# A change to a kernel

A Trainium2 kernel in raw Bass. Each change is traced through the code before it is run; then its result is given, and at the end why.

## The inputs

From the reference program:

~~~python
kernel_name = 'mk_gnn_preln_d2_gnn_r32_8db48f'
~~~

The reference program's inputs, by name, type and shape:

~~~text
x: float32 [625, 512]
src: int32 [10000]
dst: int32 [10000]
edge_type_3: int32 [10000]
node_type_3: int32 [625]
L0_gnn_W_rel: float32 [3, 512, 512]
L0_gnn_b_rel: float32 [3, 512]
L0_gnn_W_self: float32 [3, 512, 512]
L0_gnn_b_self: float32 [3, 512]
L1_gnn_W_qkv: float32 [1536, 512]
L1_gnn_b_qkv: float32 [1536]
L1_gnn_W_ff: float32 [512, 512]
L1_gnn_b_ff: float32 [512]
~~~

## The kernel

This version passes the check below. Parts that the changes do not touch are left out, as marked.

~~~python
from contextlib import ExitStack
import concourse.bass as bass
from concourse import mybir
F32 = mybir.dt.float32
F32R = mybir.dt.float32r
F16 = mybir.dt.float16
F8 = mybir.dt.float8e4
I32 = mybir.dt.int32
ALU = mybir.AluOpType
ACT = mybir.ActivationFunctionType
AX = mybir.AxisListType
P = 128
# ... lines 13 to 15 left out
def gnn_kernel(nc, x_d, src_d, dst_d, etype_d, ntype_d, wrel_d, brel_d, wself_d, bself_d,
               wqkv_d, bqkv_d, wff_d, bff_d, out_d):
    N, D = x_d.shape
    E = src_d.shape[0]
    R = wrel_d.shape[0]
    T = wself_d.shape[0]
    DK = 64
    H = D // DK
    KD = D // P
    NT = -(-N // P)
    NP = NT * P
    LAST = N - (NT - 1) * P
    EC = -(-E // P)
    ETAIL = E - (EC - 1) * P
    WIN = 32
    NW = NP // WIN
    G = 6
# ... lines 33 to 38 stand in the diff
            return ctx.enter_context(nc.sbuf_tensor(name, shape, dt))
        def sem(name):
            return ctx.enter_context(nc.semaphore(name))
        xs = sb("xs", [P, NT, D], F32)
        ident = sb("ident", [P, P], F32)
        ident16 = sb("ident16", [P, P], F16)
        b0 = sb("b0", [R + T, D], F32)
# ... lines 46 to 49 left out
        edge_keys = sb("edge_keys", [P, 2, 96], F32)
        ntype_i = sb("ntype_i", [NT, P], I32)
        ntype_f = sb("ntype_f", [NT, P], F32)
        type_mask = sb("type_mask", [P, NT, T], F32)
        mask6 = sb("mask6", [P, NT, R + T], F16)
        sel6 = sb("sel6", [P, R, R + T], F16)
        cnt6 = sb("cnt6", [R + T, NP], F32)
        bqkv_r = sb("bqkv_r", [3 * KD, P], F32)
        bqk = sb("bqk", [P, 2 * KD], F32)
# ... lines 59 to 62 left out
        win_c = sb("win_c", [NW, 4], F32)
        bounds = sb("bounds", [1, 3, 32], I32)
        bounds_f = sb("bounds_f", [1, 4, 32], F32)
# ... lines 66 to 71 stand in the diff
        denom = sb("denom", [P, NT, H], F32)
        recip = sb("recip", [P, 2, H], F32)
        norm = sb("norm", [P, 2, H], F32)
        Z_BYTES = 2 * KD * NP * 4
        W_BYTES = 2 * KD * D * 4
        RAW_BYTES = KD * D * 4
# ... lines 78 to 80 left out
        def place(name, offset, shape, dt):
            t = nc.alloc_sbuf_tensor_at(name, shape, dt, offset=arena0 + offset)
            return t
        o_z1, o_z0 = 0, Z_BYTES
        o_w = 2 * Z_BYTES
        o_raw = o_w + 2 * W_BYTES
        o_r4 = o_raw + 2 * RAW_BYTES + 2048
        o_ss = o_r4 + 4 * 4 * D * 2 * 4
        hT = place("hT", o_z1, [P, 2, KD, NP], F32R)
        zT = [place("zT_even", o_z0, [P, 2, KD, NP], F32R), place("zT_odd", o_z1, [P, 2, KD, NP], F32R)]
        h2T = place("h2T", o_z1, [P, 2, KD, NP], F32R)
        w_hl = [place(f"w_hl{i}", o_w + i * W_BYTES, [P, 2, KD, D], F32R) for i in range(2)]
        raw = [place(f"raw{i}", o_raw + i * RAW_BYTES, [P, KD, D], F32) for i in range(2)]
# ... lines 94 to 105 stand in the diff
        q_st = place("q_st", o_z0, [P, H, NP], F32R)
        k_hi = place("k_hi", o_z0 + 20480, [P, H, NP], F32R)
# ... lines 108 to 119 stand in the diff
        s_nodes = sem("s_nodes")
        s_x = sem("s_x")
        s_bias = sem("s_bias")
        s_raw = [sem("s_raw0"), sem("s_raw1")]
# ... lines 124 to 136 stand in the diff
        s_wlo = sem("s_wlo")
        s_unit = sem("s_unit")
        s_uhi = sem("s_uhi")
        s_ufree = sem("s_ufree")
        s_gemm = sem("s_gemm")
        s_acc = sem("s_acc")
        s_mc = sem("s_mc")
        s_ln = sem("s_ln")
        s_h16lo = sem("s_h16lo")
        s_mask = sem("s_mask")
        s_qk = sem("s_qk")
# ... lines 148 to 151 left out
        s_exp = sem("s_exp")
        s_tr = sem("s_tr")
# ... lines 154 to 162 left out
        s_ff = sem("s_ff")
        s_xb = sem("s_xb")
# ... lines 165 to 218 stand in the diff
            sp.wait_ge(s_fill, 3)
            for k, arr in enumerate((dst_d, etype_d, src_d)):
                k = (1, 2, 0)[k]
                sp.dma_start(edges_i[0:EC - 1, k, :],
                             arr[0:(EC - 1) * P].rearrange("(c p) -> c p", p=P)).then_inc(s_edges, 16)
                sp.dma_start(edges_i[EC - 1:EC, k, 0:ETAIL],
# ... lines 225 to 231 stand in the diff
                    w = wself_d[q].rearrange("(k p) n -> p k n", p=P)
                elif q < NWT:
# ... lines 234 to 246 left out
        def _(pool):
# ... lines 248 to 266 left out
            nc.gpsimd.tensor_copy(ident16[:], ident[:]).then_inc(s_fill, 1)
            nc.gpsimd.memset(sel6[:], 0.0).then_inc(s_fill, 1)
            nc.gpsimd.memset(mask6[:], 0.0).then_inc(s_fill, 1)
            nc.gpsimd.memset(eps_c[:], EPS).then_inc(s_fill, 1)
# ... lines 271 to 280 stand in the diff
                pool.wait_ge(s_ln, n + 1)
# ... lines 282 to 294 stand in the diff
                        pool.wait_ge(s_kcl, 2 * a + hh)
                    nc.gpsimd.tensor_copy(k_lo[other:other + 64, 2 * a + hh, :],
                                          k_lo[me:me + 64, 2 * a + hh, :].bitcast(F32)).then_inc(s_kcl, 1)
# ... lines 298 to 304 left out
        def _(act):
# ... lines 306 to 313 left out
            act.dma_start(b0[0:R, :], brel_d).then_inc(s_bias, 16)
            act.dma_start(b0[R:R + T, :], bself_d).then_inc(s_bias, 16)
            act.dma_start(bqkv_r[:], bqkv_d.rearrange("(o p) -> o p", p=P)).then_inc(s_bias, 16)
            act.dma_start(bv_rows[:], bqkv_d[2 * D:3 * D].partition_broadcast(P)).then_inc(s_bias, 16)
# ... lines 318 to 327 stand in the diff
                nc.scalar.activation(rstd[:, layer, t0:t1, 0], mv[:, layer, t0:t1, 1], ACT.Sqrt,
                                     bias=eps_c[:]).then_inc(s_std, 1)
            def store_window(w):
                act.wait_ge(s_win, w + 1)
                nc.scalar.activation(adjT[:, :, :, w * WIN:(w + 1) * WIN],
                                     banks[:, w % 2, 0:NT * R * WIN].rearrange("p (t r i) -> p t r i", t=NT, r=R),
                                     ACT.Copy).then_inc(s_adj, 1)
# ... lines 335 to 343 stand in the diff
                    return
                act.wait_ge(s_unit, number[u] + 1)
                if kind == "hT":
                    it = u[1]
                    ins = nc.scalar.activation(hT[:, 0, :, it * P:(it + 1) * P],
                                               bank(u).rearrange("p (k i) -> p k i", k=KD), ACT.Relu)
                elif kind == "h2T":
                    it = u[1]
                    ins = nc.scalar.activation(h2T[:, 0, :, it * P:(it + 1) * P],
                                               bank(u).rearrange("p (k i) -> p k i", k=KD), ACT.Relu)
                elif kind == "z":
                    _, r, dt, half = u
                    ins = nc.scalar.activation(zT[r % 2][:, 0, dt, half * HALF:(half + 1) * HALF],
                                               bank(u)[:, 0:HALF], ACT.Copy)
                elif kind == "wt":
                    _, g, kt = u
                    if u == ("wt", 0, 0):
                        act.wait_ge(s_mask, len(m_units))
                    to = wqkvT[:, 0, kt, g * D:(g + 1) * D] if g < 3 else wffT[:, 0, kt, :]
# ... lines 363 to 390 stand in the diff
                    if n_ln >= 2:
                        act.wait_ge(s_mask, n_ln - 1)
# ... lines 393 to 401 left out
                unit_part(u)
                if u[0] == "k" and u[2] == 1:
# ... lines 404 to 410 stand in the diff
            for step in attention:
                kind, n = step
# ... lines 413 to 421 stand in the diff
                    act.wait_ge(s_tr, n + 1)
                    if 4 * n + 3 >= NT * H:
                        act.wait_ge(s_pv, (4 * n + 3 - NT * H) // (2 * NT) + 1)
# ... lines 425 to 439 left out
        def _(dve):
            links = [0]
            def chain(ins):
                links[0] += 1
                ins.then_inc(s_chain, 1)
                dve.wait_ge(s_chain, links[0])
            dve.wait_ge(s_edges, 96)
            dve.wait_ge(s_fill, 11)
            nc.vector.tensor_reduce(chunk_mm[:, 0:1], edges_i[:, 1, :], AX.X, ALU.min).then_inc(s_keys, 1)
            nc.vector.tensor_reduce(chunk_mm[:, 1:2], edges_i[:, 1, :], AX.X, ALU.max).then_inc(s_keys, 1)
            nc.vector.tensor_copy(edges_f[:, 0, :], edges_i[:, 0, :]).then_inc(s_keys, 1)
            nc.vector.scalar_tensor_tensor(out=edges_f[:, 1, :], in0=edges_i[:, 2, :], scalar=float(NP),
# ... lines 452 to 457 stand in the diff
            chain(nc.vector.tensor_scalar(cover[:, 0, :], low, win_iota[:, 1:2], None, ALU.is_lt))
            chain(nc.vector.scalar_tensor_tensor(out=cover[:, 1, :], in0=high, scalar=win_iota[:, 0:1],
                                                 in1=cover[:, 0, :], op0=ALU.is_ge, op1=ALU.mult))
            chain(nc.vector.tensor_tensor_reduce(cover[:, 2, :], cover[:, 1, :], c_iota[:, 0, :], 1.0, 0.0,
                                                 ALU.mult, ALU.max, win_c[:, 1:2]))
# ... lines 463 to 469 stand in the diff
            chain(nc.vector.scalar_tensor_tensor(out=bounds_f[:, 2, 0:NW], in0=bounds_f[:, 0, 0:NW], scalar=1.0,
# ... lines 471 to 474 left out
            nc.vector.tensor_copy(bounds[:, 0, 0:NW], bounds_f[:, 0, 0:NW]).then_inc(s_keys, 1)
# ... lines 476 to 523 stand in the diff
                    nc.vector.tensor_tensor(
# ... lines 525 to 528 left out
            def unit_part(u):
# ... lines 530 to 534 left out
                if kind in ("hT", "h2T"):
                    it = u[1]
                    to = hT if kind == "hT" else h2T
# ... lines 538 to 540 left out
                    ).then_inc(s_ufree, 1)
                elif kind == "self":
                    _, t, it = u
                    m = type_mask[:, it, t:t + 1]
                    if t == 0:
                        nc.vector.tensor_scalar(self_sum[:, it, :], b, m, None, ALU.mult).then_inc(s_ufree, 1)
                    else:
                        dve.wait_ge(s_ufree, number[("self", t - 1, it)] + 1)
                        nc.vector.scalar_tensor_tensor(out=self_sum[:, it, :], in0=b, scalar=m,
                                                       in1=self_sum[:, it, :], op0=ALU.mult, op1=ALU.add
                                                       ).then_inc(s_ufree, 1)
                elif kind == "cnt":
                    half = u[1]
# ... lines 554 to 580 left out
                elif kind == "q":
                    nc.vector.engine_nop().then_inc(s_ufree, 1)
                    if u[2] == 1:
                        split_q(u[1])
                else:
                    nc.vector.engine_nop().then_inc(s_ufree, 1)
                    if u[2] == 1:
                        split_k(u[1])
            def h16_lo(it):
                dve.wait_ge(s_h16hi, it + 1)
                nc.vector.scalar_tensor_tensor(out=h16[:, 1, it, :], in0=self_sum[:, it, :], scalar=0.0,
# ... lines 592 to 628 stand in the diff
                    chain(nc.vector.tensor_tensor(self_sum[:, it, :], banks[:, it, :], self_sum[:, it, :],
# ... lines 630 to 640 left out
            for step in attention:
                kind, n = step
                if kind == "smax":
# ... lines 644 to 654 stand in the diff
                    dve.wait_ge(s_tr, n + 1)
                    if 4 * n + 3 >= NT * H:
                        dve.wait_ge(s_pv, (4 * n + 3 - NT * H) // (2 * NT) + 1)
# ... lines 658 to 683 left out
        def _(pe):
            mm = nc.tensor.matmul
            PASSES = ((0, 0), (0, 1), (1, 0))
            pe.wait_ge(s_fill, 7)
            pe.wait_ge(s_keys, 2)
            for k in range(2):
# ... lines 690 to 724 stand in the diff
                turn(w, True)
# ... lines 726 to 728 left out
                mm(banks[:, w % 2, 500:501], ident16[:], ident16[:, 0:1], start=False, stop=True,
                   skip_group_check=True).then_inc(s_win, 1)
# ... lines 731 to 733 left out
            def unit(u):
                kind = u[0]
                take_bank(u)
                b = bank(u)
# ... lines 738 to 755 stand in the diff
                    cols = slice(half * HALF, (half + 1) * HALF)
# ... lines 757 to 763 stand in the diff
                        if a < z:
                            mm(b[0:R + T, a - half * HALF:z - half * HALF], mask6[:, it, :],
                               ident16[:, a - it * P:z - it * P], start=(a == half * HALF), stop=False,
                               skip_group_check=True)
# ... lines 768 to 808 left out
                elif kind == "wt":
                    _, g, kt = u
                    q = NWT + g
                    pe.wait_ge(s_raw[q % 2], 16 * (q // 2 + 1))
                    for o in range(4):
                        ins = nc.tensor.transpose(b[:, o * P:(o + 1) * P], raw[q % 2][:, o, kt * P:(kt + 1) * P],
                                                  ident[:])
# ... lines 816 to 822 stand in the diff
                        for pw, ph in PASSES:
# ... lines 824 to 831 left out
            def gemm(to, lhs, it, weights, c0, cn, start=True):
                n = 0
                for kt in range(KD):
                    for pl, pw in PASSES:
                        ins = mm(to, lhs[:, pl, kt, it * P:(it + 1) * P], weights[:, pw, kt, c0:c0 + cn],
                                 start=(start and n == 0), stop=(n == 3 * KD - 1), skip_group_check=True)
                        n += 1
# ... lines 839 to 863 stand in the diff
                if kind == "score":
# ... lines 865 to 877 left out
                elif kind == "turn":
# ... lines 879 to 881 left out
                    for jt in range(NT):
                        s = n * NT + jt
                        f = s // 4
# ... lines 885 to 891 stand in the diff
                    it, a = divmod(n, KD)
# ... lines 893 to 925 left out
def load_bounds(eng, nc, bounds, row, nw, last):
    _, values = nc.values_load_multi_w_load_instructions(
        bounds[0:1, row, 0:nw], engines=(eng.engine,), min_val=0, max_val=last,
        skip_runtime_bounds_check_because="the vector engine clamped them")
    return values
INPUTS = ["x", "src", "dst", "edge_type_3", "node_type_3", "L0_gnn_W_rel", "L0_gnn_b_rel", "L0_gnn_W_self",
          "L0_gnn_b_self", "L1_gnn_W_qkv", "L1_gnn_b_qkv", "L1_gnn_W_ff", "L1_gnn_b_ff"]
def kernel(**inputs):
# ... lines 934 to 938 left out
    for name in INPUTS:
        a = np.ascontiguousarray(inputs[name])
        arrays[f"in_{name}_dram"] = a
        args.append(nc.dram_tensor(f"in_{name}_dram", a.shape, mybir.dt.from_np(a.dtype), kind="ExternalInput").ap())
    shape = inputs["x"].shape
    args.append(nc.dram_tensor("out_0_dram", shape, F32, kind="ExternalOutput").ap())
# ... lines 945 to 947 left out
~~~

## The check

Each version is built for the chip and then run in the instruction-level simulator with its race detector on. The run must end, and the outputs must be finite and agree with the reference within bounds. A version can fail by a data race, a semaphore race, a deadlock, NaN or inf, wrong values, a read of memory that it has not written, or a refusal by the build. The simulator fills memory that was never written with NaN and refuses most reads of bytes that still belong to an earlier tile. The race detector takes semaphore waits and drains, with what follows from them, as order. Queue order serves between TensorE's matmuls and transposes, except in the row-tile case below; on another engine it does not order a compute instruction's write after an earlier compute instruction's read, whatever the distance. It also counts as data races, when nothing orders them, two engines on one PSUM bank and 32-partition quadrant, reads included; two matmuls from different row tiles of one tiling mode into one bank and quadrant; and two Pool instructions in which different Q7 cores both read or both write the same 16 partitions, the cores being counted from each operand's start partition. A wait on an engine's compute instruction covers its earlier compute instructions. Most reads of SBUF or PSUM bytes last written under another tensor's name are refused, padding included.

## Change 1, to the kernel above

~~~diff
--- before.py
+++ after.py
@@ -33,6 +33,7 @@
     HALF = NP // 2
     NWT = R + T
     SCALE = float(DK) ** -0.5
+    NS, NPR = 3, 6
     assert (N, D, E, R, T) == (625, 512, 10000, 3, 3)
     with ExitStack() as ctx:
         def sb(name, shape, dt):
@@ -66,6 +67,7 @@
         stats = sb("stats", [P, NT, 6], F32)
         mv = sb("mv", [P, 2, NT, 2], F32)
         rstd = sb("rstd", [P, 2, NT, 2], F32)
+        shift0 = sb("shift0", [P, NT], F32)
         eps_c = sb("eps_c", [P, 1], F32)
         mask_add = sb("mask_add", [P, NT, NP], F32)
         neg_max = sb("neg_max", [P, NT, H], F32)
@@ -94,12 +96,12 @@
         h16 = place("h16", o_r4, [P, 2, NT, D], F16)
         adjT = place("adjT", o_r4 + 10240, [P, NT, R, NP], F16)
         adjT_res = place("adjT_res", o_r4 + 29440, [P, NT, R, NP], F8)
-        src_hot = place("src_hot", o_r4 + 39040, [P, G, NP], F16)
-        dst_hot = place("dst_hot", o_r4 + 46720, [P, G, R, WIN], F16)
-        iota = place("iota", o_r4 + 47872, [P, R, NP], F16)
-        mcount = place("mcount", o_r4 + 51712, [P, 2, 512], F32)
-        edges_f = place("edges_f", o_r4 + 51712, [EC, 2, P], F32)
-        mlog = place("mlog", o_r4 + 55808, [P, 2, 512], F32)
+        src_hot = place("src_hot", o_r4 + 39040, [P, 2, G, NP], F16)
+        dst_hot = place("dst_hot", o_r4 + 54400, [P, 2, G, R * WIN], F16)
+        iota = place("iota", o_r4 + 56704, [P, R, NP], F16)
+        mcount = place("mcount", o_r4 + 39040, [P, 2, 512], F32)
+        edges_f = place("edges_f", o_r4 + 60544, [EC, 2, P], F32)
+        mlog = place("mlog", o_r4 + 43136, [P, 2, 512], F32)
         self_sum = place("self_sum", o_ss, [P, NT, D], F32)
         wqkvT = place("wqkvT", o_r4, [P, 2, KD, 3 * D], F32R)
         wffT = place("wffT", o_r4 + 49152, [P, 2, KD, D], F32R)
@@ -108,12 +110,12 @@
         k_lo = place("k_lo", o_z0 + 40960, [P, H, NP], F32R)
         v_sb = place("v_sb", o_z0 + 61440, [P, NT, D], F32)
         qk_f = place("qk_f", o_ss, [P, 2, NP], F32)
-        s_sb = place("s_sb", o_r4, [P, 2, NP], F32)
-        p_sb = place("p_sb", o_r4 + 5120, [P, 4, NP], F32)
-        pT = place("pT", o_r4 + 15360, [P, NT * H, P], F32)
-        msg_f = place("msg_f", o_r4 + 35840, [P, KD, P], F32)
-        r_sb = place("r_sb", o_r4 + 37888, [P, KD, P], F32)
-        msgT = place("msgT", o_r4 + 39936, [P, 2, 2, KD, P], F32R)
+        s_sb = place("s_sb", o_r4, [P, NS, NP], F32)
+        p_sb = place("p_sb", o_r4 + 7680, [P, NPR, NP], F32)
+        pT = place("pT", o_z1, [P, NT * H, P], F32)
+        msg_f = place("msg_f", o_r4 + 23040, [P, KD, P], F32)
+        r_sb = place("r_sb", o_r4 + 25088, [P, KD, P], F32)
+        msgT = place("msgT", o_r4 + 27136, [P, 2, 2, KD, P], F32R)
         banks = ctx.enter_context(nc.psum_tensor("banks", [P, 8, 512], F32))
         s_fill = sem("s_fill")
         s_edges = sem("s_edges")
@@ -124,13 +126,16 @@
         s_keys = sem("s_keys")
         s_prep = sem("s_prep")
         s_chain = sem("s_chain")
-        s_hot = sem("s_hot")
-        s_slot = sem("s_slot")
+        s_src = [sem("s_src0"), sem("s_src1")]
+        s_dst = [sem("s_dst0"), sem("s_dst1")]
+        s_slot = [sem("s_slot0"), sem("s_slot1")]
         s_win = sem("s_win")
         s_adj = sem("s_adj")
         s_res = sem("s_res")
         s_var = sem("s_var")
+        s_norm0 = sem("s_norm0")
         s_std = sem("s_std")
+        s_y0 = sem("s_y0")
         s_y = sem("s_y")
         s_h16hi = sem("s_h16hi")
         s_whi = sem("s_whi")
@@ -165,54 +170,62 @@
         s_x1 = sem("s_x1")
         s_fin = sem("s_fin")
         s_out = [sem("s_out0"), sem("s_out1")]
-        units = []
-        side = []
-        for it in range(NT):
-            units.append(("hT", it, 0))
-        for t in range(T):
-            for it in range(NT):
-                units.append(("self", t, it))
-        assert len(units) == NW
-        n_side = len(units)
-        units += [("cnt", half, 0) for half in range(2)]
+        side = {w: [] for w in range(NW)}
+        side[1] = [("hT", 0, 0), ("hT", 1, 0)]
+        side[2] = [("hT", 2, 0), ("hT", 3, 0)]
+        side[3] = [("hT", 4, 0), ("self", 0, 0)]
+        for n in range(1, T * NT):
+            side[3 + n].append(("self", n // NT, n % NT))
         def z_units(r):
             return [("z", r, dt, half) for dt in range(KD) for half in range(2)]
-        units += z_units(0) + z_units(1) + [("gemm", 0)] + z_units(2) + [("gemm", 1)]
-        units += [("m", it, part) for it in range(NT) for part in range(2)]
-        units += [("wt", g, kt) for g in range(3) for kt in range(KD)]
-        units += [("gemm", 2), ("ln", 0), ("ln", 1), ("wt", 3, 0), ("wt", 3, 1), ("h2T", 0, 0), ("ln", 2),
-                  ("wt", 3, 2), ("wt", 3, 3), ("h2T", 1, 0), ("ln", 3), ("v", 0, 0), ("h2T", 2, 0), ("ln", 4),
-                  ("v", 1, 0), ("h2T", 3, 0), ("v", 2, 0), ("h2T", 4, 0), ("v", 3, 0), ("v", 4, 0)]
-        units += [("q", a, half) for a in range(KD) for half in range(2)]
-        units += [("k", a, half) for a in range(KD) for half in range(2)]
-        schedule = units
-        ring = [u for u in units if u[0] not in ("gemm", "ln")]
+        schedule = [("cnt", half, 0) for half in range(2)] + z_units(0) + z_units(1)
+        for it in range(NT):
+            schedule += [("gemm", 0, it), ("m", it, 0), ("m", it, 1)]
+        schedule += z_units(2)
+        wt_units = [("wt", g, kt) for g in range(3) for kt in range(KD)]
+        for it in range(NT):
+            schedule += [("gemm", 1, it)] + wt_units[3 * it:3 * it + 3]
+        for it in range(NT):
+            schedule.append(("gemm", 2, it))
+            if it >= 2:
+                schedule.append(("h2T", it - 2, 0))
+            schedule.append(("ln", it))
+            if it < KD:
+                schedule.append(("wt", 3, it))
+        schedule += [("v", 0, 0), ("v", 1, 0), ("h2T", 3, 0), ("v", 2, 0), ("h2T", 4, 0), ("v", 3, 0), ("v", 4, 0)]
+        schedule += [("k", a, half) for a in range(KD) for half in range(2)]
+        schedule += [("q", a, half) for a in range(KD) for half in range(2)]
+        ring = [u for w in range(NW) for u in side[w]] + [u for u in schedule if u[0] not in ("gemm", "ln")]
         number = {u: n for n, u in enumerate(ring)}
         def bank(u):
             return banks[:, 5 + number[u] % 3, :]
+        def used_weights(eng, q):
+            if q < T:
+                eng.wait_ge(s_unit, number[("self", q, NT - 1)] + 1)
+            else:
+                eng.wait_ge(s_gemm, q - T + 1)
         act_units = [u for u in ring if u[0] in ("hT", "z", "wt", "h2T", "q", "k")]
         act_done = {u: n + 1 for n, u in enumerate(act_units)}
         m_units = [u for u in ring if u[0] == "m"]
         def m_cols(part):
             return (0, 4 * P) if part == 0 else (4 * P, P)
         attention = []
+        LAG = 3
         for m in range(NT * H + 8):
             if m < NT * H:
                 attention += [("score", m), ("smax", m), ("exp", m)]
-            if 0 <= m - 2 < NT * H:
-                attention.append(("turn", m - 2))
-                attention += [("fill", f) for f in range(NT * NT * H // 4)
-                              if (4 * f + 3) // NT == m - 2]
+            if 0 <= m - LAG < NT * H:
+                attention.append(("turn", m - LAG))
+                attention += [("fill", f) for f in range(NT * NT * H // 4) if (4 * f + 3) // NT == m - LAG]
             if m >= 10 and (m - 10) % H == 0 and (m - 10) // H < NT:
-                attention.append(("norm", (m - 10) // H))
-                attention.append(("rb", (m - 10) // H))
-            if m >= 5 and (m - 5) % 2 == 0 and (m - 5) // 2 < NT * KD:
-                attention.append(("pv", (m - 5) // 2))
-            if m >= 12 and (m - 12) % H == 0 and (m - 12) // H < NT:
-                attention.append(("msg", (m - 12) // H))
-            if m >= 13 and (m - 13) % H == 0 and (m - 13) // H < NT:
-                attention.append(("ff", (m - 13) // H))
-                attention.append(("out", (m - 13) // H))
+                attention += [("norm", (m - 10) // H), ("rb", (m - 10) // H)]
+            if m >= LAG + 3 and (m - LAG - 3) % 2 == 0 and (m - LAG - 3) // 2 < NT * KD:
+                attention.append(("pv", (m - LAG - 3) // 2))
+            if m >= LAG + 10 and (m - LAG - 10) % H == 0:
+                attention.append(("msg", (m - LAG - 10) // H))
+            if m >= LAG + 11 and (m - LAG - 11) % H == 0:
+                attention += [("ff", (m - LAG - 11) // H), ("out", (m - LAG - 11) // H)]
+        WINDOW_CHUNKS, BOUNDS, EDGE_KEYS, MASKS, BIASES = 6, 9, 10, 14, 16
         block = ctx.enter_context(nc.Block())
         @block.sync
         def _(sp):
@@ -225,7 +238,7 @@
                              arr[(EC - 1) * P:E].rearrange("(c p) -> c p", c=1)).then_inc(s_edges, 16)
             for q in range(NWT + 4):
                 if q >= 2 and q - 2 < NWT:
-                    sp.wait_ge(s_wlo, q - 1)
+                    sp.wait_ge(s_wlo, KD * (q - 1))
                 elif q >= 2:
                     sp.wait_ge(s_unit, number[("wt", q - 2 - NWT, KD - 1)] + 1)
                 if q < T:
@@ -271,10 +284,37 @@
             pool.wait_ge(s_fill, 14)
             for r in range(R):
                 nc.gpsimd.memset(sel6[:, r, r:r + 1], 1.0).then_inc(s_fill, 1)
-            for q in range(NWT):
+            pool.wait_ge(s_keys, BOUNDS)
+            lo = load_bounds(pool, nc, bounds, 0, NW, EC)
+            hi = load_bounds(pool, nc, bounds, 1, NW, EC)
+            asked = [pool.alloc_register(name=f"asked_pool_{i}") for i in range(2)]
+            for par in range(2):
+                pool.reg_mov(asked[par], G)
+            pool.wait_ge(s_keys, EDGE_KEYS)
+            def one_hots(w):
+                par = w % 2
+                with pool.Fori(lo[w], hi[w], G) as c:
+                    pool.wait_ge(s_slot[par], pool.snap(asked[par], min_val=1, max_val=1 << 20))
+                    pool.reg_add(asked[par], asked[par], G)
+                    nc.gpsimd.tensor_tensor(
+                        dst_hot[:, par].rearrange("p g (r i) -> p g r i", r=R),
+                        iota[:, :, w * WIN:(w + 1) * WIN].unsqueeze(1).broadcast_to([P, G, R, WIN]),
+                        edge_keys[:, 1, bass.ds(c, G)].unsqueeze(2).unsqueeze(3).broadcast_to([P, G, R, WIN]),
+                        ALU.is_equal).then_inc(s_dst[par], G)
+            def weights_lo(q, kt):
                 pool.wait_ge(s_whi, q + 1)
-                nc.gpsimd.tensor_tensor(w_hl[q % 2][:, 1], raw[q % 2][:], w_hl[q % 2][:, 0].bitcast(F32),
-                                        ALU.subtract).then_inc(s_wlo, 1)
+                nc.gpsimd.tensor_tensor(w_hl[q % 2][:, 1, kt], raw[q % 2][:, kt],
+                                        w_hl[q % 2][:, 0, kt].bitcast(F32), ALU.subtract).then_inc(s_wlo, 1)
+            pieces = {0: [(0, 0), (0, 1)], 1: [(0, 2), (0, 3)]}
+            for q, w0 in ((1, 2), (2, 9), (3, 14)):
+                for kt in range(KD):
+                    pieces[w0 + kt] = [(q, kt)]
+            for w in range(NW):
+                one_hots(w)
+                for q, kt in pieces.get(w, []):
+                    weights_lo(q, kt)
+            for kt in range(KD):
+                weights_lo(4, kt)
             for n, u in enumerate(m_units):
                 _, it, part = u
                 c0, cn = m_cols(part)
@@ -282,13 +322,15 @@
                 pool.wait_ge(s_ufree, number[u] + 1)
                 nc.gpsimd.tensor_tensor(mask_add[:, it, c0:c0 + cn], mask_add[:, it, c0:c0 + cn],
                                         mlog[:, n % 2, 0:cn], ALU.subtract).then_inc(s_mask, 1)
+            for kt in range(KD):
+                weights_lo(5, kt)
             for it in range(NT):
                 pool.wait_ge(s_bias, 80)
-                pool.wait_ge(s_y, NT + it + 1)
+                pool.wait_ge(s_y, it + 1)
                 nc.gpsimd.tensor_tensor(xs[:, it, :], xs[:, it, :], bff_rows[:], ALU.add).then_inc(s_xb, 1)
             pool.wait_ge(s_xb, NT)
             for a in range(KD):
-                pool.wait_ge(s_qk, 4 * KD + 4 * (a + 1))
+                pool.wait_ge(s_qk, 4 * (a + 1))
                 for hh in range(2):
                     me, other = 64 * hh, 64 - 64 * hh
                     if a or hh:
@@ -318,10 +360,8 @@
             act.dma_start(bff_rows[:], bff_d.partition_broadcast(P)).then_inc(s_bias, 16)
             def weights_hi(q):
                 act.wait_ge(s_raw[q % 2], 16 * (q // 2 + 1))
-                if q - 2 >= T:
-                    act.wait_ge(s_gemm, q - 2 - T + 1)
-                elif q >= 2:
-                    act.wait_ge(s_unit, number[("self", q - 2, NT - 1)] + 1)
+                if q >= 2:
+                    used_weights(act, q - 2)
                 nc.scalar.activation(w_hl[q % 2][:, 0], raw[q % 2][:], ACT.Copy).then_inc(s_whi, 1)
             def standard_deviation(layer, t0, t1, count):
                 act.wait_ge(s_var, count)
@@ -335,9 +375,13 @@
             weights_hi(0)
             act.wait_ge(s_fill, 19)
             standard_deviation(0, 0, NT, 1)
-            for it in range(NT):
-                act.wait_ge(s_y, it + 1)
-                nc.scalar.activation(h16[:, 0, it, :], self_sum[:, it, :], ACT.Relu).then_inc(s_h16hi, 1)
+            act.wait_ge(s_norm0, 1)
+            def rows0(it):
+                how = dict(bias=shift0[:, it:it + 1], scale=rstd[:, 0, it, 1:2])
+                nc.scalar.activation(self_sum[:, it, :], xs[:, it, :], ACT.Identity, **how).then_inc(s_y0, 1)
+                nc.scalar.activation(h16[:, 0, it, :], xs[:, it, :], ACT.Relu, **how).then_inc(s_h16hi, 1)
+            for it in range(2):
+                rows0(it)
             def unit_part(u):
                 kind = u[0]
                 if kind not in ("hT", "z", "wt", "h2T", "q", "k"):
@@ -363,28 +407,29 @@
                     ins = nc.scalar.activation(to, bank(u), ACT.Copy)
                 else:
                     _, a, half = u
-                    n = a if kind == "q" else KD + a
+                    n = a if kind == "k" else KD + a
                     if n == 0:
-                        act.wait_ge(s_keys, 14)
+                        act.wait_ge(s_keys, BIASES)
                     if n >= 2:
                         act.wait_ge(s_qk, 4 * (n - 1))
                     ins = nc.scalar.activation(qk_f[:, n % 2, half * HALF:(half + 1) * HALF], bank(u)[:, 0:HALF],
                                                ACT.Identity, bias=bqk[:, n:n + 1],
                                                scale=-SCALE if kind == "q" else 1.0)
                 ins.then_inc(s_uhi, 1)
-            w_at = {2: 1, 11: 2, 15: 3}
+            w_at = {3: 1, 8: 2, 13: 3, 18: 4}
             for w in range(NW):
                 store_window(w)
+                if w < 3:
+                    rows0(2 + w)
+                if w >= 1:
+                    for u in side[w - 1]:
+                        unit_part(u)
                 if w in w_at:
                     weights_hi(w_at[w])
-                if w >= 1:
-                    unit_part(ring[w - 1])
-            unit_part(ring[NW - 1])
-            pending = {("z", 1, 0, 0): 4, ("z", 2, 0, 0): 5}
             n_ln = 0
-            for u in schedule[n_side:]:
-                if u in pending:
-                    weights_hi(pending[u])
+            for u in schedule:
+                if u == ("z", 2, 0, 0):
+                    weights_hi(5)
                 if u[0] == "m":
                     cn = m_cols(u[2])[1]
                     act.wait_ge(s_mc, n_ln + 1)
@@ -404,7 +449,7 @@
                     a = u[1]
                     for hh in range(2):
                         me, other = 64 * hh, 64 - 64 * hh
-                        act.wait_ge(s_qk, 4 * KD + 4 * a + hh + 1)
+                        act.wait_ge(s_qk, 4 * a + hh + 1)
                         nc.scalar.activation(k_hi[other:other + 64, 2 * a + hh, :],
                                              k_hi[me:me + 64, 2 * a + hh, :].bitcast(F32), ACT.Copy
                                              ).then_inc(s_kcp, 1)
@@ -413,9 +458,9 @@
                 if kind == "exp":
                     it, h = divmod(n, H)
                     act.wait_ge(s_smax, n + 1)
-                    if n >= 4:
-                        act.wait_ge(s_tr, -(-(n - 3) * NT // 4))
-                    nc.scalar.activation(p_sb[:, n % 4, :], s_sb[:, n % 2, :], ACT.Exp, scale=-1.0,
+                    if n >= NPR:
+                        act.wait_ge(s_tr, -(-(n - NPR + 1) * NT // 4))
+                    nc.scalar.activation(p_sb[:, n % NPR, :], s_sb[:, n % NS, :], ACT.Exp, scale=-1.0,
                                          bias=neg_max[:, it, h:h + 1],
                                          accum_out=denom[:, it, h:h + 1]).then_inc(s_exp, 1)
                 elif kind == "fill" and n % 2 == 0:
@@ -452,6 +497,11 @@
                                            in1=edges_i[:, 1, :], op0=ALU.mult, op1=ALU.add).then_inc(s_keys, 1)
             dve.wait_ge(s_nodes, 32)
             nc.vector.tensor_copy(ntype_f[:], ntype_i[:]).then_inc(s_keys, 1)
+            def statistics(layer, it):
+                chain(nc.vector.bn_stats(stats[:, it, :], xs[:, it, :]))
+                return nc.vector.bn_aggr(mv[:, layer, it, :], stats[:, it, :])
+            dve.wait_ge(s_x, 32)
+            statistics(0, 0)
             dve.wait_ge(s_prep, 1)
             low = banks[0:NW, 2, 0:EC]
             high = banks[0:NW, 2, EC:2 * EC]
@@ -463,7 +513,9 @@
             chain(nc.vector.tensor_tensor_reduce(cover[:, 2, :], cover[:, 1, :], c_iota[:, 1, :], 1.0, 0.0,
                                                  ALU.mult, ALU.max, win_c[:, 0:1]))
             chain(nc.vector.tensor_scalar(win_c[:, 0:1], win_c[:, 0:1], -1.0, float(EC), ALU.mult, ALU.add))
-            nc.vector.tensor_scalar(win_c[:, 2:3], win_c[:, 0:1], float(EC - 1), None, ALU.min).then_inc(s_keys, 1)
+            nc.vector.tensor_scalar(win_c[:, 2:3], win_c[:, 0:1], float(EC - 1), None, ALU.min
+                                    ).then_inc(s_keys, 1)
+            statistics(0, 1)
             dve.wait_ge(s_prep, 2)
             brow = banks[0:1, 3, 0:2 * NW]
             chain(nc.vector.tensor_copy(bounds_f[:, 0:2, 0:NW], brow.rearrange("p (b w) -> p b w", b=2)))
@@ -476,48 +528,44 @@
             nc.vector.tensor_copy(bounds[:, 1, 0:NW], bounds_f[:, 2, 0:NW]).then_inc(s_keys, 1)
             nc.vector.tensor_copy(bounds[:, 2, 0:1], bounds_f[:, 3, 31:32]).then_inc(s_keys, 1)
             dve.wait_ge(s_prep, 3)
-            chain(nc.vector.tensor_copy(edge_keys[:, :, 0:EC],
-                                        banks[:, 4, 0:2 * EC].rearrange("p (k c) -> p k c", k=2)))
-            for t in range(T):
-                nc.vector.tensor_scalar(type_mask[:, :, t], banks[:, 4, 160:160 + NT], float(t), None,
-                                        ALU.is_equal).then_inc(s_keys, 1)
-            nc.vector.tensor_scalar(bqk[:, 0:KD], banks[:, 4, 176:176 + KD], -SCALE, None, ALU.mult
-                                    ).then_inc(s_keys, 1)
-            nc.vector.tensor_copy(bqk[:, KD:2 * KD], banks[:, 4, 176 + KD:176 + 2 * KD]).then_inc(s_keys, 1)
-            dve.wait_ge(s_fill, 19)
-            dve.wait_ge(s_keys, 12)
-            nc.vector.tensor_copy(mask6[:, :, R:R + T], type_mask[:]).then_inc(s_keys, 1)
-            def statistics(layer, it):
-                chain(nc.vector.bn_stats(stats[:, it, :], xs[:, it, :]))
-                return nc.vector.bn_aggr(mv[:, layer, it, :], stats[:, it, :])
-            def normalise(layer, it, to):
-                nc.vector.tensor_scalar(to, xs[:, it, :], mv[:, layer, it, 0:1], rstd[:, layer, it, 1:2],
-                                        ALU.subtract, ALU.mult).then_inc(s_y, 1)
-            dve.wait_ge(s_x, 32)
-            for it in range(NT):
+            nc.vector.tensor_copy(edge_keys[:, :, 0:EC], banks[:, 4, 0:2 * EC].rearrange("p (k c) -> p k c", k=2)
+                                  ).then_inc(s_keys, 1)
+            for it in range(2, NT):
                 ins = statistics(0, it)
             ins.then_inc(s_var, 1)
-            dve.wait_ge(s_std, 1)
-            chain(nc.vector.reciprocal(rstd[:, 0, :, 1], rstd[:, 0, :, 0]))
-            for it in range(NT):
-                normalise(0, it, self_sum[:, it, :])
+            def masks():
+                for t in range(T):
+                    nc.vector.tensor_scalar(type_mask[:, :, t], banks[:, 4, 160:160 + NT], float(t), None,
+                                            ALU.is_equal).then_inc(s_keys, 1)
+                dve.wait_ge(s_fill, 19)
+                dve.wait_ge(s_keys, MASKS - 1)
+                nc.vector.tensor_copy(mask6[:, :, R:R + T], type_mask[:]).then_inc(s_keys, 1)
+            def biases():
+                dve.wait_ge(s_prep, 4)
+                nc.vector.tensor_copy(bqk[:, 0:KD], banks[:, 4, 176 + KD:176 + 2 * KD]).then_inc(s_keys, 1)
+                nc.vector.tensor_scalar(bqk[:, KD:2 * KD], banks[:, 4, 176:176 + KD], -SCALE, None, ALU.mult
+                                        ).then_inc(s_keys, 1)
+            def factors0():
+                dve.wait_ge(s_std, 1)
+                chain(nc.vector.reciprocal(rstd[:, 0, :, 1], rstd[:, 0, :, 0]))
+                nc.vector.scalar_tensor_tensor(out=shift0[:], in0=mv[:, 0, :, 0], scalar=-1.0, in1=rstd[:, 0, :, 1],
+                                               op0=ALU.mult, op1=ALU.mult).then_inc(s_norm0, 1)
             lo = load_bounds(dve, nc, bounds, 0, NW, EC)
             hi = load_bounds(dve, nc, bounds, 1, NW, EC)
             widest = dve.value_load(bounds[0:1, 2, 0:1], min_val=1, max_val=EC)
-            asked = dve.alloc_register()
-            dve.reg_mov(asked, G // 2)
+            asked = [dve.alloc_register(name=f"asked_dve_{i}") for i in range(2)]
+            for par in range(2):
+                dve.reg_mov(asked[par], G // 2)
             def one_hots(w):
+                par = w % 2
                 with dve.Fori(lo[w], hi[w], G) as c:
                     for k in range(G):
                         if k % (G // 2) == 0:
-                            dve.wait_ge(s_slot, dve.snap(asked, min_val=1, max_val=1 << 20))
-                            dve.reg_add(asked, asked, G // 2)
-                        nc.vector.tensor_scalar(src_hot[:, k, :], iota[:, 0, :],
+                            dve.wait_ge(s_slot[par], dve.snap(asked[par], min_val=1, max_val=1 << 20))
+                            dve.reg_add(asked[par], asked[par], G // 2)
+                        nc.vector.tensor_scalar(src_hot[:, par, k, :], iota[:, 0, :],
                                                 edge_keys[:, 0, bass.ds(c + k, 1)], None, ALU.is_equal
-                                                ).then_inc(s_hot, 1)
-                        nc.vector.tensor_scalar(dst_hot[:, k, :, :], iota[:, :, w * WIN:(w + 1) * WIN],
-                                                edge_keys[:, 1, bass.ds(c + k, 1)], None, ALU.is_equal
-                                                ).then_inc(s_hot, 1)
+                                                ).then_inc(s_src[par], 1)
             def residual(w):
                 dve.wait_ge(s_adj, w + 1)
                 with dve.If(widest > EXACT16 // P):
@@ -592,37 +640,46 @@
                                                in1=h16[:, 0, it, :], op0=ALU.max, op1=ALU.subtract
                                                ).then_inc(s_h16lo, 1)
             def split_q(a):
-                f = qk_f[:, a % 2, :]
+                f = qk_f[:, (KD + a) % 2, :]
                 for hh in range(2):
                     me = 64 * hh
                     nc.vector.tensor_copy(q_st[me:me + 64, 2 * a + hh, :], f[me:me + 64]).then_inc(s_qk, 1)
                 for hh in range(2):
                     me, other = 64 * hh, 64 - 64 * hh
-                    dve.wait_ge(s_qk, 4 * a + hh + 1)
+                    dve.wait_ge(s_qk, 4 * (KD + a) + hh + 1)
                     nc.vector.tensor_tensor(q_st[other:other + 64, 2 * a + hh, :], f[me:me + 64],
                                             q_st[me:me + 64, 2 * a + hh, :].bitcast(F32), ALU.subtract
                                             ).then_inc(s_qk, 1)
             def split_k(a):
-                f = qk_f[:, (KD + a) % 2, :]
+                f = qk_f[:, a % 2, :]
                 for hh in range(2):
                     me = 64 * hh
                     nc.vector.tensor_copy(k_hi[me:me + 64, 2 * a + hh, :], f[me:me + 64]).then_inc(s_qk, 1)
                 for hh in range(2):
                     me = 64 * hh
-                    dve.wait_ge(s_qk, 4 * (KD + a) + hh + 1)
+                    dve.wait_ge(s_qk, 4 * a + hh + 1)
                     nc.vector.tensor_tensor(k_lo[me:me + 64, 2 * a + hh, :], f[me:me + 64],
                                             k_hi[me:me + 64, 2 * a + hh, :].bitcast(F32), ALU.subtract
                                             ).then_inc(s_qk, 1)
+            dve.wait_ge(s_keys, EDGE_KEYS)
+            dve.wait_ge(s_fill, 12)
             for w in range(NW):
                 one_hots(w)
+                if w == 0:
+                    factors0()
+                if w == 1:
+                    masks()
+                if w == 3:
+                    biases()
                 if w >= 1:
                     residual(w - 1)
-                    unit_part(ring[w - 1])
-                    if w - 1 < NT:
-                        h16_lo(w - 1)
+                    for u in side[w - 1]:
+                        unit_part(u)
+                        if u[0] == "hT":
+                            h16_lo(u[1])
             residual(NW - 1)
-            unit_part(ring[NW - 1])
-            for u in schedule[n_side:]:
+            assert not side[NW - 1]
+            for u in schedule:
                 if u[0] == "ln":
                     it = u[1]
                     dve.wait_ge(s_acc, it + 1)
@@ -644,11 +701,11 @@
                     it, h = divmod(n, H)
                     dve.wait_ge(s_sc, n + 1)
                     dve.wait_ge(s_mask, 2 * (it + 1))
-                    if n >= 2:
-                        dve.wait_ge(s_exp, n - 1)
+                    if n >= NS:
+                        dve.wait_ge(s_exp, n - NS + 1)
                     c = 2 * (n % 2)
                     nc.vector.tensor_tensor_reduce(
-                        s_sb[:, n % 2, :].rearrange("p (a j) -> p a j", a=2), banks[:, c:c + 2, 0:HALF],
+                        s_sb[:, n % NS, :].rearrange("p (a j) -> p a j", a=2), banks[:, c:c + 2, 0:HALF],
                         mask_add[:, it, :].rearrange("p (a j) -> p a j", a=2), 1.0, 3.0e38, ALU.add, ALU.min,
                         neg_max[:, it, h:h + 1]).then_inc(s_smax, 1)
                 elif kind == "fill" and n % 2 == 1:
@@ -690,35 +747,35 @@
                 ins = mm(banks[0:NW, 2, k * EC:(k + 1) * EC], chunk_mm[:, k:k + 1].broadcast_to([EC, NW]),
                          ident[0:EC, 0:EC], start=(k == 0), stop=True, skip_group_check=True)
             ins.then_inc(s_prep, 1)
-            pe.wait_ge(s_keys, 6)
+            pe.wait_ge(s_keys, WINDOW_CHUNKS)
             for k, col in enumerate((2, 1)):
                 ins = mm(banks[0:1, 3, k * NW:(k + 1) * NW], win_c[:, col:col + 1], ident[0:NW, 0:NW],
                          start=(k == 0), stop=True, skip_group_check=True)
             ins.then_inc(s_prep, 1)
             for k in range(2):
                 nc.tensor.transpose(banks[:, 4, k * EC:(k + 1) * EC], edges_f[:, k, :], ident[0:EC, 0:EC])
-            nc.tensor.transpose(banks[:, 4, 160:160 + NT], ntype_f[:], ident[0:NT, 0:NT])
-            pe.wait_ge(s_bias, 80)
-            nc.tensor.transpose(banks[:, 4, 176:176 + 3 * KD], bqkv_r[:], ident[0:3 * KD, 0:3 * KD]
-                                ).then_inc(s_prep, 1)
-            pe.wait_ge(s_keys, 9)
+            nc.tensor.transpose(banks[:, 4, 160:160 + NT], ntype_f[:], ident[0:NT, 0:NT]).then_inc(s_prep, 1)
+            pe.wait_ge(s_keys, BOUNDS)
             lo = load_bounds(pe, nc, bounds, 0, NW, EC)
             hi = load_bounds(pe, nc, bounds, 1, NW, EC)
             widest = pe.value_load(bounds[0:1, 2, 0:1], min_val=1, max_val=EC)
-            pe.sem_inc(s_slot, G)
-            filled = pe.alloc_register()
-            pe.reg_mov(filled, G)
+            filled = [pe.alloc_register(name=f"filled_pe_{i}") for i in range(2)]
+            for par in range(2):
+                pe.sem_inc(s_slot[par], G)
+                pe.reg_mov(filled[par], G // 2)
             def turn(w, first):
+                par = w % 2
                 for k in range(G):
                     if k % (G // 2) == 0:
-                        pe.wait_ge(s_hot, pe.snap(filled, min_val=1, max_val=1 << 20))
-                        pe.reg_add(filled, filled, G)
+                        count = pe.snap(filled[par], min_val=1, max_val=1 << 20)
+                        pe.wait_ge(s_src[par], count)
+                        pe.wait_ge(s_dst[par], count)
+                        pe.reg_add(filled[par], filled[par], G // 2)
                     for jt in range(NT):
                         ins = mm(banks[:, w % 2, jt * R * WIN:(jt + 1) * R * WIN],
-                                 src_hot[:, k, jt * P:(jt + 1) * P],
-                                 dst_hot[:, k, :, :].rearrange("p r i -> p (r i)"),
+                                 src_hot[:, par, k, jt * P:(jt + 1) * P], dst_hot[:, par, k, :],
                                  start=(first and k == 0 and jt == 0), stop=True, skip_group_check=True)
-                    ins.then_inc(s_slot, 1)
+                    ins.then_inc(s_slot[par], 1)
             def window(w):
                 if w >= 2:
                     pe.wait_ge(s_res, w - 1)
@@ -738,18 +795,19 @@
                 if kind in ("hT", "h2T"):
                     it = u[1]
                     if kind == "hT":
-                        pe.wait_ge(s_y, it + 1)
+                        pe.wait_ge(s_y0, it + 1)
                         rows = self_sum[:, it, :]
                     else:
-                        pe.wait_ge(s_y, NT + it + 1)
+                        pe.wait_ge(s_y, it + 1)
                         rows = ybuf[:, it % 2, :]
                     for kt in range(KD):
                         ins = nc.tensor.transpose(b[:, kt * P:(kt + 1) * P], rows[:, kt * P:(kt + 1) * P], ident[:])
                 elif kind == "self":
                     _, t, it = u
                     if it == 0:
-                        pe.wait_ge(s_wlo, t + 1)
-                        pe.wait_ge(s_ufree, NT)
+                        pe.wait_ge(s_wlo, KD * (t + 1))
+                    if t == 0:
+                        pe.wait_ge(s_ufree, number[("hT", it, 0)] + 1)
                     ins = gemm(b, hT, it, w_hl[t % 2], 0, D)
                 elif kind == "cnt":
                     half = u[1]
@@ -757,7 +815,7 @@
                     if half == 0:
                         pe.wait_ge(s_adj, NW)
                         pe.wait_ge(s_res, NW)
-                        pe.wait_ge(s_keys, 15)
+                        pe.wait_ge(s_keys, MASKS)
                         pe.wait_ge(s_fill, 19)
                     for it in range(NT):
                         a, z = max(it * P, half * HALF), min((it + 1) * P, (half + 1) * HALF)
@@ -816,7 +874,7 @@
                 elif kind in ("q", "k"):
                     _, a, half = u
                     o = (0 if kind == "q" else D) + a * P
-                    if u == ("q", 0, 0):
+                    if u == ("k", 0, 0):
                         pe.wait_ge(s_ufree, number[("h2T", NT - 1, 0)] + 1)
                     n = 0
                     for kt in range(KD):
@@ -839,25 +897,29 @@
                 return ins
             for w in range(NW):
                 window(w)
-                unit(ring[w])
-            for u in schedule[n_side:]:
+                for u in side[w]:
+                    unit(u)
+                if w == 1:
+                    pe.wait_ge(s_bias, 80)
+                    nc.tensor.transpose(banks[:, 4, 176:176 + 3 * KD], bqkv_r[:], ident[0:3 * KD, 0:3 * KD]
+                                        ).then_inc(s_prep, 1)
+            for u in schedule:
                 if u[0] == "ln":
                     continue
                 if u[0] != "gemm":
                     unit(u)
                     continue
-                r = u[1]
-                pe.wait_ge(s_wlo, T + r + 1)
-                pe.wait_ge(s_ufree, number[("z", r, KD - 1, 1)] + 1)
-                for it in range(NT):
-                    if r == 0:
-                        pe.wait_ge(s_ufree, number[("cnt", 1, 0)] + 1)
-                        mm(banks[:, it, :], cnt6[:, it * P:(it + 1) * P], b0[:], start=True, stop=False,
-                           skip_group_check=True)
-                    ins = gemm(banks[:, it, :], zT[r % 2], it, w_hl[(T + r) % 2], 0, D, start=False)
-                    if r == R - 1:
-                        ins.then_inc(s_acc, 1)
-                if r < R - 1:
+                _, r, it = u
+                if it == 0:
+                    pe.wait_ge(s_wlo, KD * (T + r + 1))
+                    pe.wait_ge(s_ufree, number[("z", r, KD - 1, 1)] + 1)
+                if r == 0:
+                    mm(banks[:, it, :], cnt6[:, it * P:(it + 1) * P], b0[:], start=True, stop=False,
+                       skip_group_check=True)
+                ins = gemm(banks[:, it, :], zT[r % 2], it, w_hl[(T + r) % 2], 0, D, start=False)
+                if r == R - 1:
+                    ins.then_inc(s_acc, 1)
+                elif it == NT - 1:
                     ins.then_inc(s_gemm, 1)
             for step in attention:
                 kind, n = step
@@ -885,7 +947,7 @@
                         if s % 4 == 0 and f >= 2:
                             pe.wait_ge(s_pta if f % 2 == 0 else s_ptd, f // 2)
                         ins = nc.tensor.transpose(banks[:, 5 + f % 2, (s % 4) * P:(s % 4 + 1) * P],
-                                                  p_sb[:, n % 4, jt * P:(jt + 1) * P], ident[:])
+                                                  p_sb[:, n % NPR, jt * P:(jt + 1) * P], ident[:])
                         if s % 4 == 3:
                             ins.then_inc(s_tr, 1)
                 elif kind == "pv":
~~~

### Trace

1. Hunks in order.
- Constants NS=3 and NPR=6; new `shift0` [P, NT].
- Arena: `src_hot` and `dst_hot` doubled by parity; `iota`, `edges_f`, `mcount`, `mlog` moved; `s_sb` 3 deep, `p_sb` 6 deep, `pT` moved to o_z1, msg buffers moved.
- Semaphores: `s_hot` becomes `s_src[2]`/`s_dst[2]`, `s_slot` becomes a pair, `s_norm0` and `s_y0` are new.
- Schedule: side units become a dict by window; gemm is split by `it`; k comes before q; LAG=3; named `s_keys` levels.
- SP: `s_wlo` is counted in KD pieces.
- Pool: builds `dst_hot` and spreads `weights_lo` over windows by `pieces`; later s_y and s_qk offsets change.
- ACT: `rows0` normalises layer 0; `w_at = {3: 1, 8: 2, 13: 3, 18: 4}`; `exp` uses the NPR and NS rings.
- DVE: statistics moved earlier; masks, biases and factors0 go inside the window loop; only `src_hot` is built there.
- PE: bias transpose moves after window 1; `turn` waits on two semaphores; units come from `side[w]`.

2. Arena sums. `src_hot` is 2*6*640*2 = 15360 bytes: 39040 to 54400. `dst_hot` is 2*6*96*2 = 2304: to 56704. `iota` is 3*640*2 = 3840: to 60544. `edges_f` is 2*128*4 = 1024: to 61568. The r4 region is 4*4*512*2*4 = 65536 bytes before `o_ss`. The early tenants do not overlap. `mcount` (39040 to 43136) and `mlog` (43136 to 47232) reuse `src_hot`, but m units follow all windows, and the cnt unit sits behind `pe.wait_ge(s_adj, NW)`.

3. Attention buffers. `s_sb` is 3*2560 = 7680, `p_sb` 6*2560 = 15360 to 23040, `msg_f` 2048 to 25088, `r_sb` to 27136, `msgT` 2*2*4*128*4 = 8192 to 35328. `pT` is 40*512 = 20480, equal to one `h2T` of 2*4*640*4 = 20480. They fit.

4. `s_keys` levels. chunk_mm gives 2, edges_f 4, ntype_f 5, win_c 6 (WINDOW_CHUNKS), bounds 9 (BOUNDS), edge_keys 10 (EDGE_KEYS), type_mask 13, mask6 14 (MASKS), bqk 16 (BIASES). All five constants match.

5. Slot protocol, parity 1. PE gives `s_slot[1]` G = 6 credits. Pool's first trip waits for 6 and DVE's for 3 and then 6, so all proceed. Pool posts `then_inc(s_dst[par], G)`, 6 per trip. PE starts with `filled` = 3, waits for 3, then 6, and stands at 6n+3 after n trips. After window 1 with n trips, `s_dst[1]` is 6n exactly. The next turn of parity 1, the first turn of window 3, asks for 6n+3 and needs Pool's `one_hots(3)`.

6. Can Pool reach `one_hots(3)`? Pool's loop is `one_hots(w)` and then `weights_lo(q, kt)` for each entry of `pieces`.
- w=0: (0,0), (0,1). They need `s_whi` >= 1, which ACT's `weights_hi(0)` gives before the window loop.
- w=1: (0,2), (0,3), the same level.
- w=2: `for q, w0 in ((1, 2), (2, 9), (3, 14))` gives `pieces[2] = [(1, 0)]`. `weights_lo(1, 0)` runs `pool.wait_ge(s_whi, q + 1)`, so `s_whi` >= 2.

7. Who raises `s_whi` to 2? Only `weights_hi` increments it. Before the loop only `weights_hi(0)` runs. In the loop `w_at` has no key below 3, so `weights_hi(1)` runs at w=3, and after `store_window(3)`. That function begins with `act.wait_ge(s_win, w + 1)`, so `s_win` >= 4.

8. Who raises `s_win` to 4? The last matmul of `window(3)` on PE, which follows `turn(w, True)`. This turn is a plain call outside a runtime loop, so it waits for `s_dst[1]` as in step 5. That increment comes only from Pool's `one_hots(3)`, queued behind the wait of step 6. The cycle is Pool (`s_whi` 2) → ACT (`s_win` 4) → PE (`s_dst[1]`) → Pool. No data value breaks it: even if window 3 had no trips on Pool, PE would still ask for its share.

9. Are the other pairs sound? For q=2, ACT acts after store 8 and Pool waits after `one_hots(9)`; window 8 is then already supplied. For q=3, ACT is at 13 and Pool at 14, also sound. For q=4, Pool waits after all windows. Only q=1 has Pool at 2 and ACT at 3, so that pair is inverted.

10. Could an earlier thing fail? Layer-0 start: `rows0` waits for `s_norm0`, which DVE's `factors0` posts after `one_hots(0)`; `factors0` needs `s_std` 1, which needs `s_var` 1, posted before the window loop. ACT computes it before `store_window(0)`. PE's hT units wait for `s_y0`; `rows0(0)` and `rows0(1)` precede the stores. `rows0(2..4)` follow stores 0..2. Start-up moves.

11. Bank 4: PE after window 1 does `transpose(banks[:, 4, 176:...])` after waiting only for `s_bias`, while DVE's `masks()` reads `banks[:, 4, 160:160 + NT]` after `one_hots(1)`. Does anything order them? Window 1 waits for `s_src[1]`, posted before `masks()`. The `s_res` wait in `window` starts at w=2, so the printed lines show no order. The PSUM page of the Trainium skill says that two engines in one bank and quadrant at the same time collide even at different columns. The body of `take_bank` is left out, as are three lines of `window`, so a wait there cannot be excluded. This remains a possible race during window 1, before the stall.

12. Operand legality: Pool's `is_equal` reads only SBUF, with both inputs and output starting at partition 0. ACT's Identity with per-partition `bias` and `scale` is a form that the Trainium skill's ScalarE page describes. `shift0` is written by DVE and covered by `s_norm0`. No refusal appears.

13. Later hunks, briefly. k takes n = a and q takes KD+a in both ACT and DVE, and Pool's k waits are `4 * (a + 1)`: consistent. The `exp` wait for turn n-6 is ceil((n-5)*5/4), which covers 5(n-5) transposes. `smax` waits for exp n-3. These are sound but never reached.

14. Weighing. The circular wait at q=1 is closed by printed lines alone and holds for every schedule: Pool stops after window 2, PE in window 3, ACT at store 3. The bank 4 overlap is earlier in time but depends on unseen lines. The forecast is a hang, with a bank race as the main alternative.

Verdict before the run: it deadlocks (chance of passing: 3 in 100).

### Result

The version was refused by the build.

~~~text
AssertionError: tensor_tensor on nc.gpsimd: is_equal with in0 dt.float16, in1 dt.float32 and out dt.float16 has no Pool-engine datapath: with a floating-point out the Pool engine runs only pow, or add, subtract and mult on floating-point inputs (neuron-cc: NCC_IBIR766 "the Pool engine only supports pow/add/subtract/mult for float TensorTensor", or NCC_IXCG966 / NCC_IXCG083 when in0 is a 32- or 64-bit integer); use nc.vector.tensor_tensor
  line 1007, in kernel: gnn_kernel(nc, *args)
  line 259, in gnn_kernel: @block.gpsimd
  line 313, in _: one_hots(w)
  line 299, in one_hots: nc.gpsimd.tensor_tensor(
~~~

## Trying a fix

The message refuses Pool's `tensor_tensor`: `ALU.is_equal` with in0 float16 (`iota`), in1 float32 (`edge_keys`) and a float16 out (`dst_hot`). The change set this off by moving that comparison from DVE to Pool. This repair uses another producer for `s_dst`. DVE already holds the slot waits and operands, so it takes the comparison back, with parity buffers and both semaphores kept. That opens the cycle of steps 6 to 8. Pool's `s_dst` also covered `ident16`, fill 13, for PE; DVE waits only for 12, so its wait returns to 19. The bank 4 transpose of step 11 gets a wait for the three `type_mask` reads, `s_keys` 13. The change also deleted `normalise`, which layer 1 still calls on DVE; its definition returns.

~~~diff
--- before.py
+++ after.py
@@ -285,21 +285,4 @@
             for r in range(R):
                 nc.gpsimd.memset(sel6[:, r, r:r + 1], 1.0).then_inc(s_fill, 1)
-            pool.wait_ge(s_keys, BOUNDS)
-            lo = load_bounds(pool, nc, bounds, 0, NW, EC)
-            hi = load_bounds(pool, nc, bounds, 1, NW, EC)
-            asked = [pool.alloc_register(name=f"asked_pool_{i}") for i in range(2)]
-            for par in range(2):
-                pool.reg_mov(asked[par], G)
-            pool.wait_ge(s_keys, EDGE_KEYS)
-            def one_hots(w):
-                par = w % 2
-                with pool.Fori(lo[w], hi[w], G) as c:
-                    pool.wait_ge(s_slot[par], pool.snap(asked[par], min_val=1, max_val=1 << 20))
-                    pool.reg_add(asked[par], asked[par], G)
-                    nc.gpsimd.tensor_tensor(
-                        dst_hot[:, par].rearrange("p g (r i) -> p g r i", r=R),
-                        iota[:, :, w * WIN:(w + 1) * WIN].unsqueeze(1).broadcast_to([P, G, R, WIN]),
-                        edge_keys[:, 1, bass.ds(c, G)].unsqueeze(2).unsqueeze(3).broadcast_to([P, G, R, WIN]),
-                        ALU.is_equal).then_inc(s_dst[par], G)
             def weights_lo(q, kt):
                 pool.wait_ge(s_whi, q + 1)
@@ -311,5 +294,4 @@
                     pieces[w0 + kt] = [(q, kt)]
             for w in range(NW):
-                one_hots(w)
                 for q, kt in pieces.get(w, []):
                     weights_lo(q, kt)
@@ -501,4 +483,7 @@
                 chain(nc.vector.bn_stats(stats[:, it, :], xs[:, it, :]))
                 return nc.vector.bn_aggr(mv[:, layer, it, :], stats[:, it, :])
+            def normalise(layer, it, to):
+                nc.vector.tensor_scalar(to, xs[:, it, :], mv[:, layer, it, 0:1], rstd[:, layer, it, 1:2],
+                                        ALU.subtract, ALU.mult).then_inc(s_y, 1)
             dve.wait_ge(s_x, 32)
             statistics(0, 0)
@@ -567,4 +552,8 @@
                                                 edge_keys[:, 0, bass.ds(c + k, 1)], None, ALU.is_equal
                                                 ).then_inc(s_src[par], 1)
+                        nc.vector.tensor_scalar(dst_hot[:, par, k, :].rearrange("p (r i) -> p r i", r=R),
+                                                iota[:, :, w * WIN:(w + 1) * WIN],
+                                                edge_keys[:, 1, bass.ds(c + k, 1)], None, ALU.is_equal
+                                                ).then_inc(s_dst[par], 1)
             def residual(w):
                 dve.wait_ge(s_adj, w + 1)
@@ -663,5 +652,5 @@
                                             ).then_inc(s_qk, 1)
             dve.wait_ge(s_keys, EDGE_KEYS)
-            dve.wait_ge(s_fill, 12)
+            dve.wait_ge(s_fill, 19)
             for w in range(NW):
                 one_hots(w)
@@ -902,4 +891,5 @@
                 if w == 1:
                     pe.wait_ge(s_bias, 80)
+                    pe.wait_ge(s_keys, MASKS - 1)
                     nc.tensor.transpose(banks[:, 4, 176:176 + 3 * KD], bqkv_r[:], ident[0:3 * KD, 0:3 * KD]
                                         ).then_inc(s_prep, 1)
~~~

The refused instruction is gone, and DVE posts six increments on each of `s_src[par]` and `s_dst[par]` per trip, matching PE's `filled` steps of 3. DVE reaches `one_hots(3)` without `weights_hi(1)`, so the cycle opens. The wait for `s_keys` 13 needs only `one_hots(1)` and the fills. With layer 0 on ACT, `normalise` counts `s_y` from 1, as the new waits expect. The remaining risk is a fault in the reordered units or the moved arena, where ordering lines are left out. Chance of passing: 68 in 100.

The patched version passed the check.

The pass confirms that DVE can feed `s_dst` and that the run ends without a hang; the patched version was not run on a chip. It cures the fault, but gives up Pool's share of the one-hots. No run tested the wait for 19 or the bank 4 wait alone. "fill 13" and its cover for PE, and "layer 1 still calls", rest on left-out lines. The rest of the printed change stays.

## Why change 1 failed

By the message's rule for `tensor_tensor`, a comparison is outside Pool's list for a floating-point output, so the build stops while the Pool block is traced and no semaphore wait is executed. Before the change DVE made both comparisons. `weights_lo` stays legal: it subtracts F32 values. A second rule applies to `normalise`: a deleted helper must have no caller left, because Python looks up the name only when the call is traced.

The trace in hindsight. Step 12 looked at memory and start partitions and closed with "No refusal appears". It did not test the operator against the engine and the types, although the printed placements and the new call gave all of them. No step followed the deleted definition of `normalise` either.

Step 14 then ranked a hang first, although a build refusal precedes any run.

The cycle of steps 6 to 8 follows from the printed waits but was not run. The patched version still has Pool's wait for `s_whi` 2 at `w` = 2 of its loop, yet DVE now raises `s_dst`, so PE's window 3 no longer depends on Pool and that cycle is gone. The race suspected in step 11 was not run either. The patched version keeps the bias transpose in bank 4 and makes PE wait for `MASKS - 1` first, so the reads of `masks()` there are ordered before it.

To carry over. When a change moves an elementwise instruction onto Pool, check the ALU operator together with the dtype of each input and of the output, not only the memory and partitions: by this message, a floating-point-out `is_equal` tensor_tensor is refused.
